# A change to a kernel

A Trainium2 kernel in raw Bass. Each change is traced through the code before it is run; then its result is given, and at the end why.

## The inputs

From the reference program:

~~~python
kernel_name = 'mk_xattn_ffn_d1_seqx_r4_8a6e81'
~~~

The reference program's inputs, by name, type and shape:

~~~text
x: float32 [16, 256, 256]
ctx_768: float32 [16, 77, 192]
L0_xattn_Wq: float32 [256, 512]
L0_xattn_Wk: float32 [192, 512]
L0_xattn_Wv: float32 [192, 512]
L0_xattn_Wo: float32 [512, 256]
L0_xattn_bo: float32 [256]
L0_ffn_wqkv: float32 [2, 256, 1536]
L0_ffn_q_scale: float32 [2, 64]
L0_ffn_k_scale: float32 [2, 64]
L0_ffn_wo: float32 [2, 512, 256]
L0_ffn_ln_g: float32 [2, 256]
L0_ffn_ln_b: float32 [2, 256]
L0_ffn_w1: float32 [2, 256, 1364]
L0_ffn_b1: float32 [2, 1364]
L0_ffn_w2: float32 [2, 682, 256]
L0_ffn_b2: float32 [2, 256]
~~~

## The kernel

This version passes the check below. Parts that the changes do not touch are left out, as marked.

~~~python
from contextlib import ExitStack
import numpy as np
import concourse.bass as bass
from concourse import mybir
F32 = mybir.dt.float32
F32R = mybir.dt.float32r
ALU = mybir.AluOpType
ACT = mybir.ActivationFunctionType
AX = mybir.AxisListType
P = 128
SEQS, T, D = 16, 256, 256
NT = T // P
KC = D // P
HEADS, DH = 8, 64
INNER = HEADS * DH
IC = INNER // P
CTX, CD = 77, 192
LAYERS = 2
ITEMS = LAYERS * SEQS
HID = int(D * 4 * 2 / 3)
FC = -(-HID // P)
TAIL = HID - (FC - 1) * P
TAIL_G = 64
W1C = 2 * (FC - 1) + 1
QKV = 3 * INNER
EPS = 1e-5
NORM_MIN_SQ = 1e-24
QK_SCALE = 8.0
WINDOW = 128
MASKED = -1e30
FAR = 3e38
UNITS = 6
XUNITS = 4
SHIFT_PIECES = [(0, 112), (112, 15)]
WEIGHT = {name: n + 1 for n, name in enumerate(
# ... lines 36 to 50 left out
def masks():
    i, j = np.arange(P)[:, None], np.arange(P)[None, :]
    return np.stack([np.where(j < i, MASKED, 0.0), np.where(j > i, MASKED, 0.0)], 1).astype(np.float32)
def identity():
    return np.eye(P, dtype=np.float32)
def at(n, per, k):
    if isinstance(n, int):
        return n * per + k
    i, c = n
    return i * (2 * per) + (c * per + k)
def of_parity(n):
    return 16 * (n // 2 + 1) if isinstance(n, int) else n[0] * 16 + 16 * (n[1] // 2 + 1)
def plus(n, d):
    return n + d if isinstance(n, int) else (n[0], n[1] + d)
def index(n):
    return n if isinstance(n, int) else n[0] * 2 + n[1]
def later(n):
    return not (isinstance(n, int) and n == 0)
def build(nc, x, ctx_in, xwq, xwk, xwv, xwo, xbo, wqkv, qsc, ksc, wo, lng, lnb, w1, b1, w2, b2, rope, mask, ident, out):
    ctx = ExitStack()
    with ctx:
        def sb(name, shape, dt=F32, where=ctx):
            return where.enter_context(nc.sbuf_tensor(name, shape, dt))
        def sem(name):
            return ctx.enter_context(nc.semaphore(name))
        y_dram = nc.dram_tensor("y_state", (SEQS, P, NT, D), F32, kind="Internal").ap()
        x1_dram = nc.dram_tensor("x1_state", (SEQS, P, NT, D), F32, kind="Internal").ap()
        pb = ctx.enter_context(nc.psum_tensor("pb", [P, 8, 512], F32))
        ones_at = sb("ones_at", [P, P])
        id_f = ones_at[:]
        mask_t = sb("mask_t", [P, 2, P])
        half_neg = sb("half_neg", [P, 2 * HEADS])
# ... lines 83 to 105 left out
        X = ExitStack()
# ... lines 107 to 133 left out
        L = ctx.enter_context(ExitStack())
# ... lines 135 to 140 left out
        v_t = sb("v_t", [P, 2, NT, INNER], where=L)
        p_t = sb("p_t", [P, UNITS, 512], where=L)
        pt_t = sb("pt_t", [P, 4, 512], where=L)
        s_nm = sb("s_nm", [P, UNITS, 4], where=L)
        s_sum = sb("s_sum", [P, UNITS, 4], where=L)
        s_inv = sb("s_inv", [P, UNITS, 4], where=L)
        o_hi = sb("o_hi", [P, IC, T], F32R, L)
        o_lo = sb("o_lo", [P, IC, T], F32R, L)
# ... lines 149 to 198 left out
        pe_qkt, act_qkt = sem("pe_qkt"), sem("act_qkt")
        pe_s, dve_max, act_exp, dve_rec, dve_pn = sem("pe_s"), sem("dve_max"), sem("act_exp"), sem("dve_rec"), sem("dve_pn")
        pe_pt, act_pt, pe_av, act_ohi, dve_olo = sem("pe_pt"), sem("act_pt"), sem("pe_av"), sem("act_ohi"), sem("dve_olo")
        pe_wo, dve_x1, pool_x1b = sem("pe_wo"), sem("dve_x1"), sem("pool_x1b")
# ... lines 203 to 206 left out
        CONSTS = 0
        x_rows = x.rearrange("s (t p) d -> s p t d", p=P)
        out_rows = out.rearrange("s (t p) d -> s p t d", p=P)
        def one(t, n):
            return t[bass.ds(n, 1)].rearrange("o p t d -> p (o t) d")
# ... lines 212 to 238 left out
        def l_roles(g):
            a = g if not isinstance(g, int) or g < ITEMS else None
            b = plus(g, -1) if not isinstance(g, int) or 1 <= g <= ITEMS else None
            c = plus(g, -2) if not isinstance(g, int) or 2 <= g <= ITEMS + 1 else None
            d = plus(g, -3) if not isinstance(g, int) or g >= 3 else None
            return a, b, c, d, (g if isinstance(g, int) else g[1]) % 2
        def has_next(a):
            return a is not None and not (isinstance(a, int) and a == ITEMS - 1)
        QKV_PLACE = {(0, 1): 1, (0, 0): 2, (0, 2): 3, (1, 0): 4, (1, 1): 5, (1, 2): 6}
        W1_BANK = [4, 0, 1, 2, 4, 0]
        S_BANK = [3, 4, 3, 4, 3, 4]
        PT_BANK = [5, 7, 5, 7, 5, 2]
        QT_BANK = [5, 4, 1, 2]
        def heads_of(u):
            return range(u // 2 * 4 + u % 2, u // 2 * 4 + 4, 2) if u < 4 else range(u % 2, HEADS, 2)
        def layer_of(n, layer):
            return n // SEQS if isinstance(n, int) else layer
        def seq_of(n, layer):
            return n % SEQS if isinstance(n, int) else n[0] * 2 + (n[1] - layer * SEQS)
        def shifted(t):
            whole = t[:]
            return bass.AP(tensor=whole.tensor, offset=whole.offset, ap=[list(whole.ap[0]), [T + 1, KC], [1, T]])
# ... lines 261 to 263 left out
        def _(sp):
            nonlocal CONSTS
            def load_x(n):
                par = (n if isinstance(n, int) else n[1]) % 2
                sp.dma_start(x_in[:, par], one(x_rows, index(n))).then_inc(x_load[par], 16)
                sp.dma_start(c_in[0:CTX, par, 0:CD],
                             ctx_in[bass.ds(index(n), 1)].rearrange("o s d -> s (o d)")).then_inc(c_load[par], 16)
# ... lines 271 to 297 left out
            CONSTS = 16 * len(consts)
            def load_b(layer):
                sp.dma_start(raw_b[:, 0:IC * D].rearrange("p (c n) -> p c n", c=IC),
                             wo[layer].rearrange("(c p) n -> p c n", p=P)).then_inc(raw_b_in, 16)
                sp.dma_start(raw_b[:, IC * D:(IC + FC) * D].rearrange("p (c n) -> p c n", c=FC),
                             w2[layer].rearrange("(c p) n -> p c n", p=P)).then_inc(raw_b_in, 16)
            def load_qkv(layer):
                sp.dma_start(raw_a[:].rearrange("p (c n) -> p c n", c=KC),
                             wqkv[layer].rearrange("(c p) n -> p c n", p=P)).then_inc(raw_a_in, 16)
            def load_w1(layer):
                sp.dma_start(raw_a[:, 0:KC * W1C * P].rearrange("p (c n) -> p c n", c=KC),
                             w1[layer].rearrange("(c p) n -> p c n", p=P)).then_inc(raw_a_in, 16)
            load_b(0)
            def run_x(g):
                a, b, d, par = x_roles(g)
                if d is not None:
                    sp.wait_ge(x_res1, at(d, 1, 1))
                    sp.dma_start(one(x1_dram, index(d)), x1_x).then_inc(x1_store, 16)
                    sp.wait_ge(y_norm, at(d, 1, 1))
                    sp.dma_start(one(y_dram, index(d)), y_x).then_inc(y_store, 16)
                if not isinstance(g, int) or g < SEQS - 2:
                    sp.wait_ge(x_norm, at(a, 1, 1))
                    sp.wait_ge(x_bias, at(a, 1, 1))
                    sp.wait_ge(c_tr, at(a, 1, 1))
                    load_x(plus(a, 2))
                if isinstance(g, int) and g == 0:
                    sp.wait_ge(w_lo, WEIGHT["xo"])
                    load_qkv(0)
                if isinstance(g, int) and g == 1:
                    sp.wait_ge(w_lo, WEIGHT["qkv0"])
                    load_w1(0)
                    load_b(1)
                if isinstance(g, int) and g == SEQS - 1:
                    sp.wait_ge(y_store, 16 * (SEQS - 2))
                    sp.dma_start(x_cur[:], one(y_dram, 0)).then_inc(cur_load, 16)
                    sp.dma_start(x_res[:], one(y_dram, 0)).then_inc(res_load, 16)
                    sp.wait_ge(w_lo, WEIGHT["w10"])
                    load_qkv(1)
            for g in range(3):
                run_x(g)
            with sp.Fori(1, SEQS // 2 - 2) as i:
                for u in range(2):
                    run_x((i, u + 1))
            for g in range(SEQS - 3, SEQS + 2):
                run_x(g)
            second, third = slice(TAIL, 2 * TAIL), slice(2 * TAIL + 1, 3 * TAIL + 1)
            rest = slice(TAIL, 2 * TAIL + 1)
            def tail_weights(layer):
                if layer == 0:
                    sp.wait_ge(w_lo, WEIGHT["w20"])
                else:
                    sp.wait_ge(w21_lo, 2)
                sp.dma_start(w2_hi[rest, FC - 1].bitcast(F32), w2_lo[rest, FC - 1].bitcast(F32)).then_inc(tail_w, 16)
            def tail_hi(d):
                sp.wait_ge(dve_hghi, at(d, FC, FC))
                sp.dma_start(hg_hi[second, FC - 1].bitcast(F32), hg_hi[0:TAIL, FC - 1].bitcast(F32)).then_inc(tail_load, 16)
            def tail_lo(d):
                sp.wait_ge(pool_hglo, at(d, FC, FC))
                sp.dma_start(hg_hi[third, FC - 1].bitcast(F32), hg_lo[0:TAIL, FC - 1].bitcast(F32)).then_inc(tail_load, 16)
            tail_weights(0)
            sp.wait_ge(x1_store, 16 * SEQS)
            sp.wait_ge(y_store, 16 * SEQS)
            def shift_down(c):
                for first, rows in SHIFT_PIECES:
                    sp.dma_start(x1[first + 1:first + 1 + rows, :, 1], x1[first:first + rows, :, 2]).then_inc(shift_load, 16)
                sp.dma_start(x1[0:1, 1, 1], x1[P - 1:P, 0, 2]).then_inc(shift_load, 16)
            def run_l(g, layer=None):
                a, b, c, d, par = l_roles(g)
                if has_next(a):
                    sp.wait_ge(pe_xt, at(a, 1, 1))
                    sp.dma_start(x_cur[:], one(y_dram, seq_of(plus(a, 1), layer))).then_inc(cur_load, 16)
                if isinstance(d, int) and d == SEQS:
                    tail_weights(1)
                if isinstance(g, int) and g == 2:
                    sp.wait_ge(zero_made, 2)
                if c is not None:
                    sp.wait_ge(dve_x1, at(c, 1, 1))
                    shift_down(c)
                    if b is not None:
                        sp.dma_start(x_res[:], one(y_dram, seq_of(b, layer))).then_inc(res_load, 16)
                    if isinstance(g, int) and g == SEQS:
                        sp.wait_ge(w_lo, WEIGHT["v1"])
                        load_w1(1)
                    if layer_of(c, layer) == LAYERS - 1:
                        if later(plus(c, -SEQS)):
                            sp.wait_ge(pool_x1b, at(plus(c, -1), 1, 1))
                        sp.dma_start(x_orig[:], one(x1_dram, seq_of(c, layer))).then_inc(orig_load, 16)
                if d is not None:
                    tail_hi(d)
                    tail_lo(d)
                    sp.wait_ge(dve_x2, at(d, 1, 1))
                    dst = out_rows if layer_of(d, layer) == LAYERS - 1 else y_dram
                    sp.dma_start(one(dst, seq_of(d, layer)), x2[:, 1 - par]).then_inc(x2_store[1 - par], 16)
            l_iterations(sp, run_l, lambda g: None)
            for u in range(2):
                sp.wait_ge(x2_store[u], 8 * ITEMS)
        @block.tensor
        def _(pe):
            def bank(b):
                return pb[:, b]
            def split_product(dst, pairs):
                for n, (s_hi, s_lo, m_hi, m_lo) in enumerate(pairs):
                    for k, (s, m) in enumerate(((s_hi, m_hi), (s_hi, m_lo), (s_lo, m_hi))):
                        mm = pe.matmul(dst, s, m, start=(n == 0 and k == 0),
                                       stop=(n == len(pairs) - 1 and k == 2))
                return mm
            def turn_x(n):
                pe.wait_ge(cur_load, at(n, 16, 16))
                for c in range(KC):
                    for t in range(NT):
                        mm = pe.transpose(pb[:, 3, c * T + t * P:c * T + t * P + P], x_cur[:, t, c * P:c * P + P], id_f)
                mm.then_inc(pe_xt, 1)
            pe.wait_ge(id_in, 16)
            def x_turn(a, par):
                pe.wait_ge(x_norm, at(a, 1, 1))
                for c in range(KC):
                    for t in range(NT):
                        mm = pe.transpose(pb[:, 0, c * T + t * P:c * T + t * P + P], xn[:, t, c * P:c * P + P], id_f)
                mm.then_inc(x_tr, 1)
                pe.wait_ge(c_load[par], of_parity(a))
                for c in range(2):
                    mm = pe.transpose(pb[:, 1, c * P:c * P + CTX], c_in[0:CTX, par, c * P:c * P + P],
                                      id_f[0:CTX, 0:CTX])
                mm.then_inc(c_tr, 1)
            def x_scores(b, par, t):
                if t == 0:
                    pe.wait_ge(x_cq, at(b, 2, 2))
                    pe.wait_ge(x_ck, at(b, 1, 1))
                else:
                    pe.wait_ge(x_exp, at(b, XUNITS, 2))
                for k in range(4):
                    for odd in range(2):
                        r = odd * DH
                        mm = pe.matmul(pb[:, 2 + odd, k * P:k * P + CTX], xq_t[r:r + DH, par, k, t * P:t * P + P],
                                       xk_t[r:r + DH, par, k, :], start=True, stop=True)
                        if k == 3:
                            mm.then_inc(x_s, 1)
            def x_probs(b, u):
                pe.wait_ge(x_pn, at(b, XUNITS, u + 1))
                if u >= 2:
                    pe.wait_ge(x_ptc, at(b, XUNITS, u - 1))
                for k in range(4):
                    mm = pe.transpose(pb[0:CTX, u % 2, k * P:k * P + P], x_p[:, u, k, :], id_f)
                mm.then_inc(x_ptr, 1)
            def x_values(b, par, t):
                if t == 0:
                    pe.wait_ge(x_cv, at(b, 1, 1))
                pe.wait_ge(x_ptc, at(b, XUNITS, 2 * t + 2))
                for k in range(4):
                    for odd in range(2):
                        h = 2 * k + odd
                        r, col = odd * DH, (k % 2) * T + t * P
                        mm = pe.matmul(pb[r:r + DH, 6 + k // 2, col:col + P], x_v[0:CTX, par, h * DH:h * DH + DH],
                                       x_pt[0:CTX, 2 * t + odd, k, :], start=True, stop=True)
                mm.then_inc(x_av, 1)
            def x_out(a, d):
                if isinstance(d, int) and d == 0:
                    pe.wait_ge(w_lo, WEIGHT["xo"])
                pe.wait_ge(x_ohi, at(d, 2, 2))
                pe.wait_ge(x_olo, at(d, 2, 2))
                if a is not None:
                    pe.wait_ge(c_cp, at(a, 1, 1))
                for t in range(NT):
                    rows = slice(t * P, t * P + P)
                    mm = split_product(pb[:, 1, t * D:t * D + D],
                                       [(xo_hi_t[:, c, rows], xo_lo_t[:, c, rows], xo_hi[:, c], xo_lo[:, c])
                                        for c in range(IC)])
                mm.then_inc(x_wo, 1)
            def x_queries(a):
                pe.wait_ge(x_thi, at(a, 1, 1))
                pe.wait_ge(x_tlo, at(a, 1, 1))
                for c in range(IC):
                    cols = slice(c * P, c * P + P)
                    mm = split_product(pb[:, 4 + c // 2, (c % 2) * T:(c % 2) * T + T],
                                       [(xq_hi[:, k, cols], xq_lo[:, k, cols], xn_hi[:, k], xn_lo[:, k])
                                        for k in range(KC)])
                    if c % 2:
                        mm.then_inc(x_pq, 1)
            def x_keys_values(a):
                if isinstance(a, int) and a == 0:
                    pe.wait_ge(const_in, CONSTS)
                pe.wait_ge(c_cp, at(a, 1, 1))
                for c in range(IC):
                    for k in range(2):
                        mm = pe.matmul(pb[:, 6, c * P:c * P + CTX], xk_w[:, k, c * P:c * P + P], c_t[:, k, :],
                                       start=(k == 0), stop=(k == 1))
                mm.then_inc(x_pk, 1)
                for k in range(2):
                    mm = pe.matmul(pb[0:CTX, 7, :], c_t[:, k, :], xv_w[:, k, :], start=(k == 0), stop=(k == 1))
                mm.then_inc(x_pv, 1)
            def run_x(g):
                a, b, d, par = x_roles(g)
                was = 1 - par
                if isinstance(g, int) and g == 0:
                    x_turn(0, 0)
                    pe.wait_ge(w_lo, WEIGHT["xq"])
                if b is not None:
                    x_scores(b, was, 0)
                if isinstance(g, int) and g == SEQS + 1:
                    turn_x(0)
                if d is not None:
                    x_out(a, d)
                if a is not None:
                    x_queries(a)
                if b is not None:
                    x_scores(b, was, 1)
                    x_probs(b, 0)
                    if d is not None:
                        pe.wait_ge(x_res1, at(d, 1, 1))
                    x_probs(b, 1)
                if a is not None:
                    x_keys_values(a)
                if b is not None:
                    x_probs(b, 2)
                    x_probs(b, 3)
                    if a is not None:
                        pe.wait_ge(x_ck, at(a, 1, 1))
                        pe.wait_ge(x_cv, at(a, 1, 1))
                    for t in range(NT):
                        x_values(b, was, t)
                if a is not None and not (isinstance(a, int) and a == SEQS - 1):
                    x_turn(plus(a, 1), 1 - par)
            x_iterations(pe, run_x)
            QKV_BANK = {(0, 0): 0, (0, 1): 1, (0, 2): 2, (1, 0): 0, (1, 1): 1, (1, 2): 2}
            def project(a, d, t, part):
                b = QKV_BANK[t, part]
                if t == 0 and isinstance(a, int) and a == SEQS:
                    pe.wait_ge(w_lo, WEIGHT["qkv"[part] + "1"])
                if (t, part) == (0, 1):
                    pe.wait_ge(act_xhi, at(a, 1, 1))
                    pe.wait_ge(dve_xlo, at(a, 1, 1))
                if (t, part) == (0, 0):
                    if d is not None:
                        pe.wait_ge(dve_hg, at(d, FC, FC))
                elif t == 0:
                    if isinstance(a, int) and a == 0:
                        pe.wait_ge(x_res1, SEQS)
                    else:
                        pe.wait_ge(act_qkt, at(plus(a, -1), 4, 3 if part == 1 else 4))
                elif part < 2:
                    pe.wait_ge(dve_rope, at(a, NT, 1))
                else:
                    pe.wait_ge(act_v, at(a, NT, 1))
                cols = slice(part * INNER, part * INNER + INNER)
                mm = split_product(bank(b), [(xt_hi[:, c * T + t * P:c * T + t * P + P],
                                              xt_lo[:, c * T + t * P:c * T + t * P + P],
                                              wqkv_hi[:, c, cols], wqkv_lo[:, c, cols]) for c in range(KC)])
                mm.then_inc(pe_qkv, 1)
            def turn_h(b, c):
                pe.wait_ge(dve_h, at(c, 1, 1))
                if b is not None:
                    pe.wait_ge(dve_max, at(b, UNITS, 5))
                for k in range(KC):
                    for t in range(NT):
                        mm = pe.transpose(pb[:, 3, k * T + t * P:k * T + t * P + P], h_n[:, t, k * P:k * P + P], id_f)
                mm.then_inc(pe_ht, 1)
            def hidden(a, b, c, m):
                if isinstance(c, int) and c == SEQS and m % 2 == 0:
                    pe.wait_ge(w11_lo, m // 2 + 1)
                if m == 0:
                    pe.wait_ge(dve_hhi, at(c, 1, 1))
                    pe.wait_ge(dve_hlo, at(c, 1, 1))
                    if b is not None:
                        pe.wait_ge(dve_max, at(b, UNITS, UNITS))
                if m == 1 and a is not None:
                    pe.wait_ge(dve_rope, at(a, NT, NT))
                if m == 3 and b is not None:
                    pe.wait_ge(act_pt, at(b, UNITS, UNITS))
                if m >= 4:
                    pe.wait_ge(dve_hg, at(c, FC, m - 3))
                for part in range(2 if m < FC - 1 else 1):
                    n = 2 * m + part
                    mm = split_product(pb[:, W1_BANK[m], part * T:part * T + T],
                                       [(w1_hi[:, k, n], w1_lo[:, k, n], h_hi[:, k], h_lo[:, k]) for k in range(KC)])
                mm.then_inc(pe_w1, 1)
            def scores(a, b, j):
                if j == 0:
                    pe.wait_ge(act_qkt, at(b, 4, 4))
                    if a is not None:
                        pe.wait_ge(act_xhi, at(a, 1, 1))
                        pe.wait_ge(dve_xlo, at(a, 1, 1))
                else:
                    pe.wait_ge(dve_max, at(b, UNITS, 2 * j))
                win1 = j < 2
                keys = T if win1 else P
                q_cols = slice(P, T) if win1 else slice(0, P)
                heads = 512 // keys
                for k in range(heads):
                    for u in (2 * j, 2 * j + 1):
                        h = heads_of(u)[k]
                        ch, r = h // 2, (h % 2) * DH
                        mm = pe.matmul(pb[:, S_BANK[u], k * keys:k * keys + keys], qk_t[r:r + DH, 0, ch, q_cols],
                                       qk_t[r:r + DH, 1, ch, 0:keys], start=True, stop=True)
                        if k == heads - 1:
                            mm.then_inc(pe_s, 1)
            def turn_p(a, b, d, u):
                pe.wait_ge(dve_pn, at(b, UNITS, u + 1))
                if u == 1 and d is not None:
                    pe.wait_ge(dve_x2, at(d, 1, 1))
                if 2 <= u < 5:
                    pe.wait_ge(act_pt, at(b, UNITS, u - 1))
                if u == 5 and a is not None:
                    pe.wait_ge(act_v, at(a, NT, NT))
                for k in range(4):
                    mm = pe.transpose(pb[:, PT_BANK[u], k * P:k * P + P], p_t[:, u, k * P:k * P + P], id_f)
                mm.then_inc(pe_pt, 1)
            def weigh(b, c, par, j):
                pe.wait_ge(act_pt, at(b, UNITS, 2 * j + 2))
                if j == 0:
                    pe.wait_ge(act_v, at(b, NT, NT))
                    if c is not None:
                        pe.wait_ge(dve_x1, at(c, 1, 1))
                for k in range(2 if j < 2 else 4):
                    for t in range(NT if j < 2 else 1):
                        for u in (2 * j, 2 * j + 1):
                            h = heads_of(u)[k]
                            r, col = (h % 2) * DH, (h // 2 % 2) * T + (P if j < 2 else 0)
                            piece = 2 * k + t if j < 2 else k
                            mm = pe.matmul(pb[r:r + DH, 6 + h // 4, col:col + P], v_t[:, par, t, h * DH:h * DH + DH],
                                           pt_t[:, u % 4, piece * P:piece * P + P],
                                           start=(t == 0), stop=(t == NT - 1 or j == 2))
                mm.then_inc(pe_av, 1)
            def feed(c, d, k):
                if k == 0:
                    if c is not None:
                        pe.wait_ge(dve_olo, at(c, 2, 2))
                if isinstance(d, int) and d == SEQS and k % 3 == 0:
                    pe.wait_ge(w21_lo, k // 3 + 1)
                pe.wait_ge(dve_hghi, at(d, FC, k + 1))
                pe.wait_ge(pool_hglo, at(d, FC, k + 1))
                if k == FC - 1:
                    pe.wait_ge(tail_load, at(d, 32, 32))
                    if isinstance(d, int) and d % SEQS == 0:
                        pe.wait_ge(tail_w, 16 * (d // SEQS + 1))
                    products = ((hg_hi, w2_hi),)
                else:
                    products = ((hg_hi, w2_hi), (hg_hi, w2_lo), (hg_lo, w2_hi))
                for t in range(NT):
                    rows = slice(t * P, t * P + P)
                    for j, (s, m) in enumerate(products):
                        mm = pe.matmul(pb[:, 7, t * D:t * D + D], s[:, k, rows], m[:, k],
                                       start=(k == 0 and j == 0 and t == 0), stop=(k == FC - 1 and t == NT - 1))
                if k == FC - 1:
                    mm.then_inc(pe_w2, 1)
            def out_product(c, half):
                pe.wait_ge(dve_olo, at(c, 2, half + 1))
                if half == 0 and isinstance(c, int) and c == SEQS:
                    pe.wait_ge(wo1_lo, 1)
                for t in range(NT):
                    rows = slice(t * P, t * P + P)
                    for k in (2 * half, 2 * half + 1):
                        for j, (s, m) in enumerate(((o_hi, wo_hi), (o_hi, wo_lo), (o_lo, wo_hi))):
                            mm = pe.matmul(pb[:, 6, t * D:t * D + D], s[:, k, rows], m[:, k],
                                           start=(k == 0 and j == 0 and t == 0), stop=(k == IC - 1 and j == 2 and t == NT - 1))
                if half:
                    mm.then_inc(pe_wo, 1)
            def turn_next(a, b, c):
                if c is not None:
                    pe.wait_ge(act_h, at(c, KC, KC))
                elif b is not None:
                    pe.wait_ge(dve_max, at(b, UNITS, 5))
                turn_x(plus(a, 1))
            def turn_qk(a, b, c, k):
                if k == 0:
                    pe.wait_ge(pool_qk, at(a, NT, NT))
                elif k == 1 and c is not None:
                    pe.wait_ge(dve_hg, at(c, FC, 5))
                elif k == 1 and b is not None:
                    pe.wait_ge(dve_max, at(b, UNITS, UNITS))
                elif k == 3 and c is None:
                    pe.wait_ge(act_v, at(a, NT, NT))
                for j in range(2):
                    for t in range(NT):
                        col = (2 * k + j) * P
                        mm = pe.transpose(pb[:, QT_BANK[k], j * T + t * P:j * T + t * P + P],
                                          r_cos[:, t, col:col + P], id_f)
                mm.then_inc(pe_qkt, 1)
            def run_l(g, layer=None):
                a, b, c, d, par = l_roles(g)
                if b is not None:
                    scores(a, b, 0)
                if a is not None:
                    project(a, d, 0, 1)
                if a is not None:
                    project(a, d, 0, 0)
                if d is not None:
                    feed(c, d, 0)
                    feed(c, d, 1)
                if b is not None:
                    scores(a, b, 1)
                if a is not None:
                    project(a, d, 0, 2)
                if d is not None:
                    feed(c, d, 2)
                if a is not None:
                    project(a, d, 1, 0)
                if d is not None:
                    feed(c, d, 3)
                    feed(c, d, 4)
                if b is not None:
                    scores(a, b, 2)
                    turn_p(a, b, d, 0)
                if a is not None:
                    project(a, d, 1, 1)
                if d is not None:
                    feed(c, d, 5)
                if c is not None:
                    turn_h(b, c)
                if a is not None:
                    project(a, d, 1, 2)
                if b is not None:
                    turn_p(a, b, d, 1)
                    turn_p(a, b, d, 2)
                if has_next(a):
                    turn_next(a, b, c)
                if b is not None:
                    weigh(b, c, 1 - par, 0)
                    turn_p(a, b, d, 3)
                if c is not None:
                    hidden(a, b, c, 0)
                if b is not None:
                    turn_p(a, b, d, 4)
                if c is not None:
                    hidden(a, b, c, 1)
                    hidden(a, b, c, 2)
                if b is not None:
                    turn_p(a, b, d, 5)
                    weigh(b, c, 1 - par, 1)
                    weigh(b, c, 1 - par, 2)
                if c is not None:
                    hidden(a, b, c, 3)
                    hidden(a, b, c, 4)
                if b is not None:
                    out_product(b, 0)
                if c is not None:
                    hidden(a, b, c, 5)
                if a is not None:
                    turn_qk(a, b, c, 0)
                    turn_qk(a, b, c, 1)
                    turn_qk(a, b, c, 2)
                    turn_qk(a, b, c, 3)
                if b is not None:
                    out_product(b, 1)
            def between(g):
                if g == 0:
                    pe.wait_ge(w_lo, WEIGHT["w10"])
            l_iterations(pe, run_l, between)
        @block.scalar
        def _(act):
            def split_hi(name, src, dst):
                nc.scalar.activation(dst, src, ACT.Copy).then_inc(w_hi, 1)
            act.wait_ge(raw_a_in, 32)
            split_hi("xq", raw_a[:, 0:KC * INNER].rearrange("p (c n) -> p c n", c=KC), xq_hi[:])
            split_hi("xo", raw_a[:, KC * INNER:KC * INNER + IC * D].rearrange("p (c n) -> p c n", c=IC), xo_hi[:])
            def split_third(g, m):
                if not isinstance(g, int) or not 1 <= g <= 2:
                    return
                if g == 1:
                    act.wait_ge(raw_a_in, 48)
                    cols = slice(m * INNER, m * INNER + INNER)
                    e = nc.scalar.activation(wqkv_hi[:, :, cols], raw_a[:].rearrange("p (c n) -> p c n", c=KC)[:, :, cols],
                                             ACT.Copy)
                else:
                    act.wait_ge(raw_a_in, 64)
                    chunks = slice(m * 4, min(m * 4 + 4, W1C))
                    e = nc.scalar.activation(w1_hi[:, :, chunks], raw_a[:, 0:KC * W1C * P].rearrange(
                        "p (c m n) -> p c m n", c=KC, n=P)[:, :, chunks], ACT.Copy)
                if m == 2:
                    e.then_inc(w_hi, 1)
            def x_turned(a):
                act.wait_ge(x_tr, at(a, 1, 1))
                nc.scalar.activation(xn_hi[:].rearrange("p c t -> p (c t)"), pb[:, 0], ACT.Copy).then_inc(x_thi, 1)
                act.wait_ge(c_tr, at(a, 1, 1))
                nc.scalar.activation(c_t[:], pb[:, 1, 0:2 * P].rearrange("p (c n) -> p c n", c=2)[:, :, 0:CTX],
                                     ACT.Copy).then_inc(c_cp, 1)
            def x_exps(b, u):
                act.wait_ge(x_max, at(b, XUNITS, u + 1))
                if later(b):
                    act.wait_ge(x_ptr, at(plus(b, -1), XUNITS, u + 1))
                for k in range(4):
                    e = nc.scalar.activation(x_p[:, u, k, :], pb[:, 2 + u % 2, k * P:k * P + CTX], ACT.Exp,
                                             bias=x_nm[:, u, k:k + 1], scale=1.0, accum_out=x_sum[:, u, k:k + 1])
                e.then_inc(x_exp, 1)
            def x_probs_copy(b, u):
                act.wait_ge(x_ptr, at(b, XUNITS, u + 1))
                nc.scalar.activation(x_pt[0:CTX, u].rearrange("p k n -> p (k n)"), pb[0:CTX, u % 2],
                                     ACT.Copy).then_inc(x_ptc, 1)
            def run_x(g):
                a, b, d, par = x_roles(g)
                if isinstance(g, int) and g == 0:
                    x_turned(0)
                if b is not None:
                    x_exps(b, 0)
# ... lines 791 to 825 left out
            def x_hi(n):
                act.wait_ge(pe_xt, at(n, 1, 1))
                dst = shifted(xt_hi)
                nc.scalar.activation(dst, pb[:, 3].rearrange("p (c t) -> p c t", c=KC), ACT.Copy).then_inc(act_xhi, 1)
# ... lines 830 to 836 left out
            def copy_v(a, t, par):
                act.wait_ge(pe_qkv, at(a, 6, QKV_PLACE[t, 2]))
                nc.scalar.activation(v_t[:, par, t], pb[:, 2], ACT.Copy).then_inc(act_v, 1)
# ... lines 840 to 857 left out
            def probs_copy(b, u):
                act.wait_ge(pe_pt, at(b, UNITS, u + 1))
                if u == 4:
                    act.wait_ge(pe_av, at(b, 3, 1))
# ... lines 862 to 864 left out
            def exps(b, j):
                heads = 2 if j < 4 else 4
                keys = 512 // heads
                act.wait_ge(dve_max, at(b, UNITS, j + 1))
                for k in range(heads):
                    pu = p_t[:, j, k * keys:k * keys + keys]
# ... lines 871 to 873 left out
            def out_hi(b):
                act.wait_ge(pe_av, at(b, 3, 3))
                for k in range(2):
                    nc.scalar.activation(o_hi[:, 2 * k:2 * k + 2].rearrange("p c t -> p (c t)"), pb[:, 6 + k],
                                         ACT.Copy).then_inc(act_ohi, 1)
            def copy_qk(a, k):
                act.wait_ge(pe_qkt, at(a, 4, k + 1))
                nc.scalar.activation(qk_t[:, k // 2, 2 * (k % 2):2 * (k % 2) + 2].rearrange("p c t -> p (c t)"),
                                     pb[:, QT_BANK[k]], ACT.Copy).then_inc(act_qkt, 1)
# ... lines 883 to 893 left out
            def run_l(g, layer=None):
                a, b, c, d, par = l_roles(g)
                if a is not None:
                    square(a, 0, 0)
                    square(a, 0, 1)
                if b is not None:
                    exps(b, 0)
                    exps(b, 1)
                    exps(b, 2)
                if a is not None:
                    copy_v(a, 0, par)
                if b is not None:
                    exps(b, 3)
                    probs_copy(b, 0)
                    exps(b, 4)
                if c is not None:
                    scale_h(c, layer)
                if a is not None:
                    square(a, 1, 0)
                if b is not None:
                    probs_copy(b, 1)
                if a is not None:
                    square(a, 1, 1)
                if b is not None:
                    probs_copy(b, 2)
                    exps(b, 5)
                    probs_copy(b, 3)
                    probs_copy(b, 4)
                if has_next(a):
                    x_hi(plus(a, 1))
                if a is not None:
                    copy_v(a, 1, par)
                if c is not None:
                    gelu(c, 0, layer)
                    next_weights(g, 0)
                if b is not None:
                    probs_copy(b, 5)
                if c is not None:
                    gelu(c, 1, layer)
                    next_weights(g, 1)
                if b is not None:
                    out_hi(b)
                if c is not None:
                    gelu(c, 2, layer)
                    next_weights(g, 2)
                    gelu(c, 3, layer)
                    gelu(c, 4, layer)
                    gelu(c, 5, layer)
                if a is not None:
                    copy_qk(a, 0)
                    copy_qk(a, 1)
                    copy_qk(a, 2)
                    copy_qk(a, 3)
# ... lines 947 to 962 left out
        def _(dve):
            def split_lo(name, src, hi, lo):
                dve.wait_ge(w_hi, WEIGHT[name])
                nc.vector.tensor_tensor(lo, src, hi.bitcast(F32), ALU.subtract).then_inc(w_lo, 1)
# ... lines 967 to 972 left out
            def x_lo(n):
                dve.wait_ge(act_xhi, at(n, 1, 1))
                nc.vector.tensor_tensor(shifted(xt_lo), pb[:, 3].rearrange("p (c t) -> p c t", c=KC),
                                        shifted(xt_hi).bitcast(F32), ALU.subtract).then_inc(dve_xlo, 1)
# ... lines 977 to 991 left out
            def x_turned_lo(a):
                dve.wait_ge(x_thi, at(a, 1, 1))
                nc.vector.tensor_tensor(xn_lo[:].rearrange("p c t -> p (c t)"), pb[:, 0],
                                        xn_hi[:].rearrange("p c t -> p (c t)").bitcast(F32),
                                        ALU.subtract).then_inc(x_tlo, 1)
            def x_maxes(b, u):
                dve.wait_ge(x_s, at(b, XUNITS, u + 1))
                nc.vector.tensor_reduce(x_nm[:, u], pb[:, 2 + u % 2].rearrange("p (k n) -> p k n", k=4)[:, :, 0:CTX],
                                        AX.X, ALU.max, negate=True).then_inc(x_max, 1)
# ... lines 1001 to 1100 left out
            def split_h_hi(c):
                dve.wait_ge(act_h, at(c, KC, KC))
                flat = lambda t: t.rearrange("p c t -> p (c t)")
                nc.vector.tensor_copy(flat(h_hi[:]), flat(h_f)).then_inc(dve_hhi, 1)
            def split_h_lo(c):
                flat = lambda t: t.rearrange("p c t -> p (c t)")
                dve.wait_ge(dve_hhi, at(c, 1, 1))
                nc.vector.tensor_tensor(flat(h_lo[:]), flat(h_f), flat(h_hi[:]).bitcast(F32), ALU.subtract).then_inc(dve_hlo, 1)
            def squares(a, t):
                dve.wait_ge(act_sq, at(a, 4, 2 * t + 2))
                nc.vector.tensor_reduce(n_sq[:, t], qk_sq[:].rearrange("p (h d) -> p h d", d=DH), AX.X,
                                        ALU.add).then_inc(dve_ss, 1)
            def clamp(a, t):
                dve.wait_ge(dve_ss, at(a, NT, t + 1))
                nc.vector.tensor_scalar(n_cl[:, t], n_sq[:, t], NORM_MIN_SQ, None, ALU.max).then_inc(dve_cl, 1)
# ... lines 1116 to 1129 left out
            def maxes(b, j):
                heads = 2 if j < 4 else 4
                keys = 512 // heads
                m = mask_t[:].rearrange("p a n -> p (a n)")[:, 2 * P - keys:]
                dve.wait_ge(pe_s, at(b, UNITS, j + 1))
                if later(b):
                    dve.wait_ge(pe_pt, at(plus(b, -1), UNITS, j + 1))
                dve.sem_inc(scores_seen, 1)
                for k in range(heads):
                    e = nc.vector.tensor_tensor_reduce(p_t[:, j, k * keys:k * keys + keys],
                                                       pb[:, S_BANK[j], k * keys:k * keys + keys], m, -1.0, FAR, ALU.add,
                                                       ALU.min, s_nm[:, j, k:k + 1])
                e.then_inc(dve_max, 1)
            def inverse_sums(b, u):
                heads = 2 if u < 4 else 4
                dve.wait_ge(act_exp, at(b, UNITS, u + 1))
                nc.vector.reciprocal(s_inv[:, u, 0:heads], s_sum[:, u, 0:heads]).then_inc(dve_rec, 1)
            def norm_probs(b, u):
                heads = 2 if u < 4 else 4
                dve.wait_ge(dve_rec, at(b, UNITS, u + 1))
                pu = p_t[:, u].rearrange("p (k n) -> p k n", k=heads)
                nc.vector.tensor_tensor(pu, pu, s_inv[:, u, 0:heads].unsqueeze(2).broadcast_to(
                    [P, heads, 512 // heads]), ALU.mult).then_inc(dve_pn, 1)
# ... lines 1153 to 1161 left out
            def gate_hi(c, m):
                rows = P if m < FC - 1 else TAIL
                dve.wait_ge(dve_hg, at(c, FC, m + 1))
                nc.vector.tensor_copy(hg_hi[0:rows, m], hg[0:rows, m]).then_inc(dve_hghi, 1)
# ... lines 1166 to 1172 left out
            def out_lo(b, k):
                dve.wait_ge(act_ohi, at(b, 2, k + 1))
                hi = o_hi[:, 2 * k:2 * k + 2].rearrange("p c t -> p (c t)")
                nc.vector.tensor_tensor(o_lo[:, 2 * k:2 * k + 2].rearrange("p c t -> p (c t)"), pb[:, 6 + k],
                                        hi.bitcast(F32), ALU.subtract).then_inc(dve_olo, 1)
# ... lines 1178 to 1261 left out
            def between(g):
                if g == 0:
                    dve.wait_ge(const_made, 2 * LAYERS)
                elif g == 2:
                    dve.wait_ge(zero_made, 2)
            l_iterations(dve, run_l, between)
        @block.gpsimd
        def _(pool):
# ... lines 1270 to 1274 left out
            def deviation(var, eps_out, out, n, s_in, s_in_v, s_eps, s_out):
                pool.wait_ge(s_in, s_in_v)
                nc.gpsimd.tensor_tensor(eps_out, var, eps_t[:], ALU.add).then_inc(s_eps, 1)
                pool.wait_ge(s_eps, at(n, 1, 1))
                nc.gpsimd.tensor_tensor(out, eps_out, half_neg[:, 0:NT], ALU.pow).then_inc(s_out, 1)
            def x_bias_rows(a, par):
                pool.wait_ge(x_load[par], of_parity(a))
                nc.gpsimd.tensor_tensor(x_b[:, par], x_in[:, par], bo_t[:].unsqueeze(1).broadcast_to([P, NT, D]),
                                        ALU.add).then_inc(x_bias, 1)
# ... lines 1284 to 1295 left out
                    deviation(x_mv[:, 0, :, 1], x_ve[:, 0], x_rs[:, 0], n, x_bmv, at(n, 1, 1), x_eps, x_rst)
                if d is not None and not (isinstance(d, int) and d >= SEQS - 2):
                    x_bias_rows(plus(d, 2), par)
            x_iterations(pool, run_x)
            nc.gpsimd.memset(x1[:, 0, 1], 0.0)
            nc.gpsimd.memset(hg_hi[:, FC - 1].bitcast(F32), 1.0).then_inc(zero_made, 1)
            def inverse_norms(a, t):
                pool.wait_ge(dve_cl, at(a, NT, t + 1))
                nc.gpsimd.tensor_tensor(n_inv[:, t], n_cl[:, t], half_neg[:], ALU.pow).then_inc(pool_inv, 1)
            def add_parts(a, t):
                pool.wait_ge(dve_rope, at(a, NT, t + 1))
                nc.gpsimd.tensor_tensor(r_cos[:, t], r_cos[:, t], r_sin[:, t], ALU.add).then_inc(pool_sum, 1)
            def norm_qk(a, t):
                pool.wait_ge(pool_inv, at(a, NT, t + 1))
                pool.wait_ge(pool_sum, at(a, NT, t + 1))
                rows = r_cos[:, t].rearrange("p (h d) -> p h d", d=DH)
                nc.gpsimd.tensor_tensor(rows, rows, n_inv[:, t].unsqueeze(2).broadcast_to([P, 2 * HEADS, DH]),
                                        ALU.mult).then_inc(pool_qk, 1)
            def kept_rows(c, d, layer):
                pool.wait_ge(dve_x1, at(c, 1, 1))
                if d is not None:
                    pool.wait_ge(dve_x2, at(d, 1, 1))
                if layer_of(c, layer) == LAYERS - 1:
                    pool.wait_ge(orig_load, at(plus(c, -SEQS), 16, 16))
                    more = x_orig[:].rearrange("p t (c n) -> p t c n", c=KC)
                else:
                    more = b2_t[:].rearrange("p (c n) -> p c n", c=KC).unsqueeze(1).broadcast_to([P, NT, KC, P])
                nc.gpsimd.tensor_tensor(x1b[:].rearrange("p t (c n) -> p t c n", c=KC), x1[:, :, 0:3:2], more,
                                        ALU.add).then_inc(pool_x1b, 1)
            def gate_lo(c, m):
                rows = P if m < FC - 1 else TAIL
                pool.wait_ge(dve_hghi, at(c, FC, m + 1))
                nc.gpsimd.tensor_tensor(hg_lo[0:rows, m], hg[0:rows, m], hg_hi[0:rows, m].bitcast(F32),
                                        ALU.subtract).then_inc(pool_hglo, 1)
            def next_wo():
                pool.wait_ge(w_hi, WEIGHT["wo1"])
                nc.gpsimd.tensor_tensor(wo_lo[:], raw_b[:, 0:IC * D].rearrange("p (c n) -> p c n", c=IC), wo_hi[:].bitcast(F32),
                                        ALU.subtract).then_inc(wo1_lo, 1)
            def next_w1(k):
                chunks = slice(4 * k, min(4 * k + 4, W1C))
                pool.wait_ge(w_hi, WEIGHT["w11" + "abc"[k]])
                nc.gpsimd.tensor_tensor(w1_lo[:, :, chunks], raw_a[:, 0:KC * W1C * P].rearrange(
                    "p (c m n) -> p c m n", c=KC, n=P)[:, :, chunks], w1_hi[:, :, chunks].bitcast(F32),
                    ALU.subtract).then_inc(w11_lo, 1)
            def next_w2(half):
                chunks = slice(3 * half, 3 * half + 3)
                pool.wait_ge(w_hi, WEIGHT["w21"])
                nc.gpsimd.tensor_tensor(w2_lo[:, chunks], raw_b[:, IC * D:].rearrange("p (c n) -> p c n", c=FC)[:, chunks],
                                        w2_hi[:, chunks].bitcast(F32), ALU.subtract).then_inc(w21_lo, 1)
            def run_l(g, layer=None):
                a, b, c, d, par = l_roles(g)
                if d is not None:
                    gate_lo(d, 2)
                    gate_lo(d, 3)
                    gate_lo(d, 4)
                    gate_lo(d, 5)
                if isinstance(g, int) and g == SEQS + 3:
                    next_w2(1)
                if isinstance(g, int) and g == SEQS + 1:
                    next_wo()
                if isinstance(g, int) and g == SEQS + 2:
                    next_w1(0)
                if c is not None:
                    deviation(l_mv[:, :, 1], l_ve[:], l_rs[:], c, dve_bmv, at(c, 1, 1), pool_eps, pool_rst)
                if a is not None:
                    add_parts(a, 0)
                    if isinstance(g, int) and g == SEQS + 2:
                        next_w1(1)
                        next_w1(2)
                    inverse_norms(a, 0)
                    norm_qk(a, 0)
                    add_parts(a, 1)
                    inverse_norms(a, 1)
                    norm_qk(a, 1)
                if c is not None:
                    kept_rows(c, d, layer)
                    gate_lo(c, 0)
                    gate_lo(c, 1)
                if isinstance(g, int) and g == SEQS + 2:
                    next_w2(0)
            l_iterations(pool, run_l, lambda g: None)
def kernel(x, ctx_768, L0_xattn_Wq, L0_xattn_Wk, L0_xattn_Wv, L0_xattn_Wo, L0_xattn_bo, L0_ffn_wqkv, L0_ffn_q_scale,
           L0_ffn_k_scale, L0_ffn_wo, L0_ffn_ln_g, L0_ffn_ln_b, L0_ffn_w1, L0_ffn_b1, L0_ffn_w2, L0_ffn_b2):
    import concourse.bacc as bacc
    from concourse.bass_utils import run_bass_kernel_spmd
    def rows_padded(w, rows):
        w = np.asarray(w)
        p = np.zeros(w.shape[:-2] + (rows,) + w.shape[-1:], w.dtype)
        p[..., :w.shape[-2], :] = w
        return p
    w1 = np.asarray(L0_ffn_w1)
    b1 = np.asarray(L0_ffn_b1)
    w1_p = np.zeros((LAYERS, D, W1C, P), w1.dtype)
    b1_p = np.zeros((LAYERS, P, 2, FC), b1.dtype)
    for m in range(FC):
        n = P if m < FC - 1 else TAIL
        for part in range(2):
            src = slice(part * HID + m * P, part * HID + m * P + n)
            chunk, to = (2 * m + part, 0) if m < FC - 1 else (W1C - 1, part * TAIL_G)
            w1_p[:, :, chunk, to:to + n] = w1[:, :, src]
            b1_p[:, to:to + n, part, m] = b1[:, src]
    w2 = rows_padded(L0_ffn_w2, FC * P)
    tail = w2[:, HID - TAIL:HID]
    w2[:, HID:HID + TAIL] = tail
    w2[:, HID + TAIL + 1:HID + 2 * TAIL + 1] = tail
    for row in (HID + TAIL, HID + 2 * TAIL + 1):
        w2[LAYERS - 1, row] = np.asarray(L0_ffn_b2)[LAYERS - 1]
    by_channel = lambda v: np.ascontiguousarray(np.asarray(v).reshape(LAYERS, KC, P).transpose(0, 2, 1))
    arrays = {
        "x": np.asarray(x), "ctx": np.asarray(ctx_768),
        "xwq": np.asarray(L0_xattn_Wq), "xwk": rows_padded(L0_xattn_Wk, 2 * P), "xwv": rows_padded(L0_xattn_Wv, 2 * P),
        "xwo": np.asarray(L0_xattn_Wo), "xbo": np.asarray(L0_xattn_bo),
        "wqkv": np.asarray(L0_ffn_wqkv), "qsc": np.asarray(L0_ffn_q_scale), "ksc": np.asarray(L0_ffn_k_scale),
        "wo": np.asarray(L0_ffn_wo), "lng": by_channel(L0_ffn_ln_g), "lnb": by_channel(L0_ffn_ln_b),
        "w1": w1_p.reshape(LAYERS, D, W1C * P), "b1": b1_p,
        "w2": w2, "b2": np.asarray(L0_ffn_b2)[0],
        "rope": rope_tables(), "mask": masks(), "ident": identity(),
    }
    nc = bacc.Bacc("TRN2", target_bir_lowering=False, num_devices=1)
    args = []
    for name, a in arrays.items():
        arrays[name] = a = np.ascontiguousarray(a)
        args.append(nc.dram_tensor(name, a.shape, mybir.dt.from_np(a.dtype), kind="ExternalInput").ap())
    args.append(nc.dram_tensor("out", (SEQS, T, D), F32, kind="ExternalOutput").ap())
    build(nc, *args)
    r = run_bass_kernel_spmd(nc, [arrays], core_ids=[0])
    return r.results[0]["out"]
~~~

## The check

Each version is built for the chip and then run in the instruction-level simulator with its race detector on. The run must end, and the outputs must be finite and agree with the reference within bounds. A version can fail by a data race, a semaphore race, a deadlock, NaN or inf, wrong values, a read of memory that it has not written, or a refusal by the build. The simulator fills memory that was never written with NaN and refuses most reads of bytes that still belong to an earlier tile.

## Change 1, to the kernel above

~~~diff
--- before.py
+++ after.py
@@ -366,8 +366,6 @@
                 if has_next(a):
                     sp.wait_ge(pe_xt, at(a, 1, 1))
                     sp.dma_start(x_cur[:], one(y_dram, seq_of(plus(a, 1), layer))).then_inc(cur_load, 16)
-                if isinstance(d, int) and d == SEQS:
-                    tail_weights(1)
                 if isinstance(g, int) and g == 2:
                     sp.wait_ge(zero_made, 2)
                 if c is not None:
@@ -382,6 +380,8 @@
                         if later(plus(c, -SEQS)):
                             sp.wait_ge(pool_x1b, at(plus(c, -1), 1, 1))
                         sp.dma_start(x_orig[:], one(x1_dram, seq_of(c, layer))).then_inc(orig_load, 16)
+                if isinstance(d, int) and d == SEQS:
+                    tail_weights(1)
                 if d is not None:
                     tail_hi(d)
                     tail_lo(d)
@@ -401,6 +401,9 @@
                         mm = pe.matmul(dst, s, m, start=(n == 0 and k == 0),
                                        stop=(n == len(pairs) - 1 and k == 2))
                 return mm
+            def idle_products(n, b):
+                for _ in range(n):
+                    pe.transpose(pb[:, b, 0:P], id_f, id_f)
             def turn_x(n):
                 pe.wait_ge(cur_load, at(n, 16, 16))
                 for c in range(KC):
@@ -490,15 +493,20 @@
                 was = 1 - par
                 if isinstance(g, int) and g == 0:
                     x_turn(0, 0)
+                    idle_products(18, 4)
                     pe.wait_ge(w_lo, WEIGHT["xq"])
                 if b is not None:
                     x_scores(b, was, 0)
                 if isinstance(g, int) and g == SEQS + 1:
                     turn_x(0)
+                if isinstance(g, int) and g >= SEQS:
+                    idle_products(8, 4)
                 if d is not None:
                     x_out(a, d)
                 if a is not None:
                     x_queries(a)
+                if isinstance(g, int) and g < 2:
+                    idle_products(50 if g == 0 else 30, 7)
                 if b is not None:
                     x_scores(b, was, 1)
                     x_probs(b, 0)
@@ -508,7 +516,11 @@
                 if a is not None:
                     x_keys_values(a)
                 if b is not None:
+                    if isinstance(g, int) and g == SEQS:
+                        idle_products(18, 4)
                     x_probs(b, 2)
+                    if isinstance(g, int) and g == SEQS:
+                        idle_products(8, 4)
                     x_probs(b, 3)
                     if a is not None:
                         pe.wait_ge(x_ck, at(a, 1, 1))
@@ -674,6 +686,8 @@
                 mm.then_inc(pe_qkt, 1)
             def run_l(g, layer=None):
                 a, b, c, d, par = l_roles(g)
+                if isinstance(g, int) and g < 2:
+                    idle_products(5, 7)
                 if b is not None:
                     scores(a, b, 0)
                 if a is not None:
@@ -689,6 +703,8 @@
                     project(a, d, 0, 2)
                 if d is not None:
                     feed(c, d, 2)
+                if isinstance(g, int) and g < 2:
+                    idle_products(18 if g == 0 else 6, 7)
                 if a is not None:
                     project(a, d, 1, 0)
                 if d is not None:
@@ -710,6 +726,8 @@
                     turn_p(a, b, d, 2)
                 if has_next(a):
                     turn_next(a, b, c)
+                if isinstance(g, int) and g == 0:
+                    idle_products(86, 7)
                 if b is not None:
                     weigh(b, c, 1 - par, 0)
                     turn_p(a, b, d, 3)
@@ -720,6 +738,8 @@
                 if c is not None:
                     hidden(a, b, c, 1)
                     hidden(a, b, c, 2)
+                if isinstance(g, int) and g == 1:
+                    idle_products(26, 7)
                 if b is not None:
                     turn_p(a, b, d, 5)
                     weigh(b, c, 1 - par, 1)
@@ -727,6 +747,8 @@
                 if c is not None:
                     hidden(a, b, c, 3)
                     hidden(a, b, c, 4)
+                if isinstance(g, int) and g == 1:
+                    idle_products(11, 3)
                 if b is not None:
                     out_product(b, 0)
                 if c is not None:
@@ -1353,15 +1375,13 @@
                     next_w2(1)
                 if isinstance(g, int) and g == SEQS + 1:
                     next_wo()
-                if isinstance(g, int) and g == SEQS + 2:
-                    next_w1(0)
                 if c is not None:
                     deviation(l_mv[:, :, 1], l_ve[:], l_rs[:], c, dve_bmv, at(c, 1, 1), pool_eps, pool_rst)
                 if a is not None:
                     add_parts(a, 0)
                     if isinstance(g, int) and g == SEQS + 2:
-                        next_w1(1)
-                        next_w1(2)
+                        for k in range(3):
+                            next_w1(k)
                     inverse_norms(a, 0)
                     norm_qk(a, 0)
                     add_parts(a, 1)
~~~

### Trace

1. Hunks in order.
   - SP `run_l`: `tail_weights(1)` (waits on `w21_lo`, increments `tail_w`) moves below the shift, residual and `x_orig` loads, still before `tail_hi(d)`.
   - PE: new `idle_products(n, b)`, n transposes of `id_f` into `pb[:, b, 0:128]`, with no wait and no increment.
   - PE `run_x`: bank 4 at g=0, at g>=16, and twice at g=16; bank 7 at g=0 and g=1 after `x_queries`.
   - PE `run_l`: bank 7 at the start and after `feed(c, d, 2)` for g<2; bank 7, 86 times, at g=0; bank 7, 26 times, at g=1 before `turn_p(..., 5)`; bank 3, 11 times, at g=1 before `out_product(b, 0)`.
   - Pool `run_l`, g=18: `next_w1(0)` moves from before `deviation` to after `add_parts(a, 0)`.

2. Operand legality. `id_f = ones_at[:]` is [128,128] F32 in SBUF, and the output is 128 fp32 columns of one bank. PE writes PSUM, which is its legal target. `pe.wait_ge(id_in, 16)` precedes the first call, so the source is loaded. The existing calls use the same identity as operand. Nothing is refused here.

3. SP move. `d == SEQS` is g=19, with c=17 and b=18. Could SP now wait on something that needs `tail_w`? Before the moved call SP waits for `dve_x1` of item 17, whose product `out_product(17, ...)` ran on PE at g=18, and for `pool_x1b` of item 16, made by `kept_rows` at Pool g=18. PE needs `tail_w` >= 32 only in `feed(17, 16, 5)` at g=19. The printed producers all lie before that feed, so no cycle shows. `w21_lo` >= 2 comes from `next_w2(0)` (g=18) and `next_w2(1)` (g=19, after the `gate_lo(d, ...)` calls). The weight copy still starts after both.

4. Pool move. At g=18, a=18 and c=16. PE `hidden` with c=16, m=0 waits for `w11_lo` >= 1. The Pool now first waits for `dve_bmv` of 16 and for `dve_rope` >= 2*18+1. The latter needs `project(a, d, 0, 0)` and `(0, 1)`, which PE issues before `hidden`. PE's own `hidden` m=1 waits for `dve_rope` of both halves, so rope is already expected ahead of the remaining hidden products. `dve_bmv` feeds `scale_h`, `h_n` and the h split that `hidden` m=0 waits for anyway. The DVE order is partly left out, but no printed line closes a cycle. The chunk order 0, 1, 2 is kept, so the `w11_lo` counts keep their meaning.

5. `run_x`, bank 4. At g=0 nothing has used bank 4, and `x_queries(0)` follows on the same engine. At g=16 the last `x_queries` was item 15. `x_scores(15, ..., 0)` before the new calls waits `x_cq` >= 2*15+2 = 32, the count for both query banks. Nothing writes queries afterwards, so the calls at g=16 and g=17 are covered, given that the left-out copies increment `x_cq`.

6. `run_x`, bank 7. At g=0 it is unused. At g=1, `x_keys_values(0)` has written values there; has the `x_cv` copy finished? PE has waited for `x_cq`, `x_ck`, and for `x_thi` and `x_tlo` of item 1. The copier's place in its queue is left out. The next printed writer of bank 7, `x_keys_values(1)`, also has no direct `x_cv` wait, so its order comes through the copier's queue. The place of the new call cannot be decided fully from the print. It stays open and the forecast does not rest on it.

7. `run_l`, g=0 and the start of g=1. The last x-phase writer of bank 7 was `x_values(15)`. `x_out` for item 15 at g=17 waits `x_ohi` and `x_olo` at 32, so its readers are done. In g=0 only a=0 exists, so no `turn_p`, `weigh` or `feed` touches bank 7. The 5, 18 and 86 transposes meet nobody. At g=1 (a=1, b=0, c and d None) the 5 and the 6 come before `turn_p(..., 1)`, the first real use of bank 7. They close too.

8. `run_l`, g=1, the 26 transposes into bank 7. PE order there: `turn_p` 0 (bank 5), 1 (bank 7), 2 (bank 5), `turn_next`, `weigh(..., 0)` with heads 0 to 3 (bank 6), `turn_p` 3 into `PT_BANK[3]` = 7, `turn_p` 4 into bank 5, then the new call. `hidden` is skipped as c is None. Has the content of bank 7 been copied by then?
   The last wait before the call is in `turn_p` 4: `pe.wait_ge(act_pt, at(b, UNITS, u - 1))`, i.e. `act_pt` >= 3, the copies of u = 0, 1, 2. The copy of u=3 brings `act_pt` to 4. It is awaited only by `weigh(b, c, 1 - par, 1)`, after the new call. The `act_v` wait of `turn_p` 5 also comes after it.

9. The other side: ACT issues `probs_copy(b, 2)`, `exps(b, 5)`, `probs_copy(b, 3)`. That copy waits `pe_pt` >= 4, which `turn_p` 3 provides. The tail of `probs_copy` is left out, but the banks are named by `PT_BANK` and `pt_t` slot 3 must be filled from what `turn_p` 3 wrote. With `act_pt` = 3, ACT still has four heads of `exps(b, 5)` to run before the copy. PE needs only `dve_pn` >= 5 for `turn_p` 4 and is then free. So its writes to `pb[:, 7, 0:128]` and ACT's read of bank 7 have no order between them. The Trainium skill's PSUM page says that TensorE writing and ScalarE reading one bank and quadrant together raises a collision. Beyond that, a write that lands first replaces one head's transposed probabilities by the identity.

10. `run_l`, g=1, 11 transposes into bank 3. `turn_next` put item 2 there, read by `x_hi(2)` on ACT and `x_lo(2)` on DVE. `turn_p` 5 waits `act_v` >= 4, and ACT issues `copy_v(a, 1, par)` after `x_hi`, so ACT is done. For DVE no PE wait on `dve_xlo` of item 2 stands before this call; the printed one is in the next iteration. The DVE order is left out, so this is a second suspect, weaker and later.

11. Weighing. The SP and Pool moves close as far as printed. The calls in fresh banks are harmless. The 26 transposes into bank 7 at g=1 overwrite a bank whose reader is awaited only afterwards. The race detector should report that PE write against the ACT read before any output is compared. Wrong values would be the consequence behind it. The forecast is a data race on PSUM bank 7.

Verdict before the run: it fails with a data race (chance of passing: 5 in 100).

### Result

The version failed with a data race.

~~~text
PsumBankConflict: PSUM bank conflict (core 0): Activation READ(pb) and the earlier PE WRITE(pb) both use PSUM bank 7, partitions 0-31, and nothing orders them: the earlier instruction is PE instruction #2212 and engine Activation is only synchronized with PE instructions through #2192.
Prior Instruction I-1908 :  PE Matmult out=[dt.float32@pb_set+3584:[[4096, 128], [1, 128]]] in=[dt.float32@ones_at_set:[[128, 128], [1, 128]], dt.float32@ones_at_set:[[128, 128], [1, 128]]] start_tensor_calc=True stop_tensor_calc=True is_transpose=True tile_size=(128, 128) tile_position=(0, 0) 
Current Instruction I-8439 : ACT Activation wait:S[pe_pt]>=4 out=[dt.float32@pt_t_set+1536:[[2048, 128], [1, 512]]] in=[dt.float32@pb_set+3584:[[4096, 128], [1, 512]], 0, 1, 0] func=ActivationFunctionType.Copy  update:S[act_pt]++1
~~~

## Trying a fix

Steps 8 and 9 found this: I-8439 is the copy behind `pe_pt` >= 4, ordered only through PE #2192, while #2212 is one of `idle_products(26, 7)`. A repair can supply `act_pt` >= 4 first. Step 10's bank 3 lacks a DVE wait; bank 5 is already awaited there.

~~~diff
--- before.py
+++ after.py
@@ -740,4 +740,5 @@
                     hidden(a, b, c, 2)
                 if isinstance(g, int) and g == 1:
+                    pe.wait_ge(act_pt, at(b, UNITS, 4))
                     idle_products(26, 7)
                 if b is not None:
@@ -749,5 +750,5 @@
                     hidden(a, b, c, 4)
                 if isinstance(g, int) and g == 1:
-                    idle_products(11, 3)
+                    idle_products(11, 5)
                 if b is not None:
                     out_product(b, 0)
~~~

At g=1 the count 4 means that ACT has copied unit 3 out of bank 7. That copy needs only PE work already issued, so the wait should not deadlock, and `weigh` 1 asks for the same count. Bank 5 is free after `weigh` 2, which waits for all six copies; `turn_qk` writes it next. The remaining risk is a later fault, hidden by the early stop, in the SP or Pool move, whose printed orders appear to close. Chance of passing: 91 in 100.

The patched version passed the check.

The run confirms that the two changed calls, the SP and Pool moves and the other fillers pass the check; the patched version was not run on a chip. The patch cures the fault and keeps every filler. PE gives up running the 26 products before the copy of unit 3. They could instead follow `weigh` 2, in bank 5. That the wait cannot deadlock rested partly on left-out DVE order. The bank 3 hunk was not tested alone, so a race there stays unproven. What it lacks for certain is only a direct `dve_xlo` wait: `turn_p` 5 waits for `dve_pn` >= 6 before that call, which orders it if the left-out DVE order puts `x_lo(2)` before `norm_probs(0, 5)`.

## Why change 1 failed

The deciding rule is in the message and on the Trainium skill's PSUM page: two engines on one bank and quadrant need an order between them, and a TensorE write together with a ScalarE access raises PSUM_COLLISION on a chip. There the identity can also overwrite probabilities not yet copied.

Before the change, the next PE write to bank 7 after `turn_p` 3 was in `weigh(b, c, 1 - par, 1)`, whose own `act_pt` wait protected the copy.

The trace in hindsight. The forecast was right. Step 8 decided it. Step 9 overstates the damage: "replaces one head's transposed probabilities by the identity". For u = 3 there are 2 heads of 256 keys, so columns 0 to 127 hold one of a head's two key blocks: head 5, keys 0 to 127.

Step 10's second suspect, bank 3 against `x_lo(2)`, is not reported. It rests on left-out DVE order.

Steps 3 to 6 leaned in part on left-out lines. The patched version keeps the SP and Pool moves and the bank 7 call at g=1 of `run_x`, so the check accepts them.

To carry over. When filler PE writes are put into a PSUM bank, find the bank's last real product and check that the waits PE has already passed, directly or through another engine, put the filler after every read of that product, not merely after the previous copy.
